# A change to a kernel

A Trainium2 kernel in raw Bass. Each change is traced through the code before it is run; then its result is given, and at the end why.

## The inputs

From the reference program:

~~~python
kernel_name = 'mk_perceiver_d1_seqx_r8_30aa33'
~~~

The reference program's inputs, by name, type and shape:

~~~text
x: float32 [32, 64, 128]
ctx_1024: float32 [32, 1601, 128]
_lenS2: int32 [32]
L0_xattn_Wq: float32 [128, 1024]
L0_xattn_Wk: float32 [128, 1024]
L0_xattn_Wv: float32 [128, 1024]
L0_xattn_Wo: float32 [1024, 128]
L0_xattn_q_norm_w: float32 [64]
L0_xattn_k_norm_w: float32 [64]
L0_attn_w_qkv: float32 [128, 3072]
L0_attn_w_out: float32 [1024, 128]
L0_ffn_w_gate: float32 [384, 128]
L0_ffn_w_up: float32 [384, 128]
L0_ffn_w_down: float32 [128, 384]
~~~

## The kernel

This version passes the check below. Parts that the changes do not touch are left out, as marked.

~~~python
from contextlib import ExitStack
import concourse.bass as bass
from concourse import mybir
F32 = mybir.dt.float32
F32R = mybir.dt.float32r
I32 = mybir.dt.int32
ALU = mybir.AluOpType
ACT = mybir.ActivationFunctionType
AX_X = mybir.AxisListType.X
P = 128
B, L, D = 32, 64, 128
S = 1601
H, HD = 16, 64
HL = H * L
HALF = 512
PAIRS = H // 2
TILES = B * L // P
NC = (S + P - 1) // P
LAST = S - (NC - 1) * P
FF = 384
QBLOCK = 32
EPS = 1e-5
MASKED = -1e30
QMAX = 32767.0
WMAX = 7.0
TINY = 1e-12
ROUND = 12582912.0
SIG_ROUND = 192.0
SIG_MAX = 65535.0 / 65536.0
EXP_LN = "natural_log_exp_and_others"
def rows_of(c):
    return P if c < NC - 1 else LAST
def bc(ap, shape):
    return ap.unsqueeze(2).to_broadcast(shape)
class Turns:
    def __init__(self, sem, slots, per=1):
        self.sem, self.slots, self.per = sem, slots, per
    def start(self, eng):
        eng.sem_inc(self.sem, self.slots * self.per)
    def ended(self, t, steps=None):
        return (t + self.slots) * self.per + (self.per if steps is None else steps)
    def reusable(self, t):
        return t * self.per + self.per
def newton(dve, v, y, t, out, done, base):
    dve.tensor_tensor(t, y, y, ALU.mult).then_inc(done, 1)
    dve.wait_ge(done, base + 1)
    dve.scalar_tensor_tensor(out=t, in0=t, scalar=-0.5, in1=v, op0=ALU.mult, op1=ALU.mult).then_inc(done, 1)
    dve.wait_ge(done, base + 2)
    dve.scalar_tensor_tensor(out=out, in0=t, scalar=1.5, in1=y, op0=ALU.add, op1=ALU.mult).then_inc(done, 1)
def skewed(eng, tiles, ahead, now):
    ahead(0, 0)
    with eng.Fori(0, tiles // 2 - 1) as i:
        for s in range(2):
            ahead(i * 2 + s + 1, 1 - s)
            now(i * 2 + s, s)
    ahead(tiles - 1, 1)
    now(tiles - 2, 0)
    now(tiles - 1, 1)
def as_heads(bank):
    return bank[:, :].rearrange("p (h b l) -> p h b l", h=4, b=2)
def heads_of(part, s, k):
    first = 8 * (k // 2) + k % 2
    rows = part[:, 2 * s:2 * s + 2, :].rearrange("p b (h l) -> p b h l", l=L)
    return rows[:, :, first:first + 7:2, :].rearrange("p b h l -> p h b l")
def turn_of(t, s):
    return (t - s) // 2
# ... lines 67 to 78 left out
        self.rows = 1 <= p <= B
        self.values = 0 <= n - NC - LAG < B * NC
        self.shift = 0 <= n + 1 - NC - LAG < B * NC
        self.finish = p >= 2
LAG = 6
CREDIT = 2 * NC
TURN_AHEAD = NC - 1
KEYS_AHEAD = NC - 2
EARLY = 9
TURN_Q, CARRY_Q = 2, 3
QUERY_STEPS = TILES + CARRY_Q
KEYS_FROM = 5
CHUNK = 4
def each_step(eng, query, step, keys_from=KEYS_FROM):
    for i in range(QUERY_STEPS):
        query(i)
        if 0 <= i - keys_from < NC:
            step(-1, i - keys_from, On(-1, i - keys_from))
    for p in (0, 1):
# ... lines 98 to 105 left out
def slot_of(c, ring):
    return c % ring if c < NC - 1 else ring
def at_step(p, c, ahead):
    return p + (c + ahead) // NC, (c + ahead) % NC
def back(c, ring):
    return NC if c == NC - 1 else ring if c >= ring else ring + 1
def cross_attention(nc, sem, ident, x, ctx_in, Wq, Wk, q_norm_w, k_norm_w, lens, qs, ut_out):
    RING, PRING = 4, 3
    G = HL // P
    UW = D + 1
    with ExitStack() as ctx:
        def sb(name, shape, dt=F32):
            return ctx.enter_context(nc.sbuf_tensor(name, shape, dt))
        def ps(name, shape):
            return ctx.enter_context(nc.psum_tensor(name, shape, F32))
# ... lines 121 to 150 left out
        def early(at, width):
            return t_sb[:, at * HL:at * HL + width]
        xall, xn, xsq = early(0, TILES * D), early(2, TILES * D), early(4, TILES * D)
        xT, q_stat = early(6, 2 * CHUNK * P), early(7, 4 * TILES * H)
        q_ring, q_sq, q_normed, q_turned = early(8, 8 * HL), early(16, 2 * HL), early(18, 2 * HL), early(20, 2 * HL)
# ... lines 156 to 158 left out
        s_ps = [ps(f"s_ps{h}", [P, HALF]) for h in range(2)]
        u_ps = [ps(f"u_ps{k}", [P, HALF]) for k in range(3)]
        x_ps = ps("x_ps", [P, HALF])
        wk_in, w_hi_ready, w_ready, ones_ready = sem("wk_in"), sem("w_hi_ready"), sem("w_ready"), sem("ones_ready")
        x_in = [sem(f"x_in{j}") for j in range(TILES // CHUNK)]
        wq_in, norm_w_in, lens_in, rows_ready = sem("wq_in"), sem("norm_w_in"), sem("lens_in"), sem("rows_ready")
        ident_ready, row_ready, qkw_ready, mask_steps = sem("ident_ready"), sem("row_ready"), sem("qkw_ready"), sem("mask_steps")
        wk_turned, wkT_ready = sem("wk_turned"), sem("wkT_ready")
        ln_steps, ln_var, ln_log, ln_rough, xn_ready = sem("ln_steps"), sem("ln_var"), sem("ln_log"), sem("ln_rough"), sem("xn_ready")
        x_turned, xT_ready = sem("x_turned"), sem("xT_ready")
        q_proj, q_saved, q_squared, q_summed = sem("q_proj"), sem("q_saved"), sem("q_squared"), sem("q_summed")
        q_ms, q_log, q_rough, q_steps = sem("q_ms"), sem("q_log"), sem("q_rough"), sem("q_steps")
        q_normal, q_turn, qT_ready, q_carried = sem("q_normal"), sem("q_turn"), sem("qT_ready"), sem("q_carried")
        q_out_act, q_out_dve = sem("q_out_act"), sem("q_out_dve")
        q_stored = [sem(f"q_stored{s}") for s in range(2)]
        q_hi_ready, q_ready = Turns(sem("q_hi_ready"), 2), Turns(sem("q_ready"), 2)
        stage_in = [sem(f"stage_in{s}") for s in range(RING + 1)]
        q_in, rows_in, ut_stored = sem("q_in"), sem("rows_in"), Turns(sem("ut_stored"), 1, 16)
        turned = Turns(sem("turned"), CREDIT)
        hi_ready = Turns(sem("cT_hi_ready"), CREDIT)
# ... lines 179 to 202 left out
        def half(h):
            return slice(h * HALF, (h + 1) * HALF)
        def part(late):
            return slice(EARLY * H, NC * H) if late else slice(0, EARLY * H)
        def scores_at(p, c, at=0, width=HL):
            return t_sb[0:rows_of(c), bass.ds((p % 2) * (NC * HL) + (c * HL + at), width)]
        @block.sync
        def _(sp):
            def load_stage(p, c):
                s = slot_of(c, RING)
                sp.wait_ge(turned.sem, turned.ended(p * NC + c - back(c, RING)))
                sp.dma_start(stage[0:rows_of(c), s, :],
                             ctx_in[bass.ds(p, 1), c * P:c * P + rows_of(c), :].rearrange("b p d -> (b p) d")
                             ).then_inc(stage_in[s], 16)
            def load_q(p):
                sp.wait_ge(q_ready.sem, q_ready.ended(p - 1))
                for s in range(2):
                    if not isinstance(p, int) or p >= 2:
                        sp.wait_ge(q_stored[s], 8 * TILES)
                    elif s == 0:
                        sp.wait_ge(q_stored[s], 16)
                sp.dma_start(q_plain[:, :], qs[bass.ds(p, 1), :, :].rearrange("b d n -> (b d) n")).then_inc(q_in, 16)
            def load_x(j):
                tokens = x.rearrange("b l d -> (b l) d")[j * CHUNK * P:(j + 1) * CHUNK * P, :]
                sp.dma_start(xall[:, j * CHUNK * D:(j + 1) * CHUNK * D].rearrange("p (t d) -> p t d", d=D),
                             tokens.rearrange("(t p) d -> p t d", p=P)).then_inc(x_in[j], 16)
            def query(i):
                t = i - CARRY_Q
                if t >= 0:
                    sp.wait_ge(q_out_act, 2 * t + 2)
                    sp.wait_ge(q_out_dve, 2 * t + 2)
                    sp.dma_start(qs[2 * t:2 * t + 2, :, :].rearrange("b d n -> d b n"),
                                 carried_out[:, 2 * (t % 2):2 * (t % 2) + 2, :]).then_inc(q_stored[t % 2], 16)
# ... lines 236 to 263 left out
        def _(pool):
            def shift(b, m, c):
                r = rows_of(c)
                if c == 0:
                    pool.wait_ge(best_ready.sem, best_ready.ended(b))
                if c == 0 and isinstance(b, int) and b == 0:
                    for s in range(2):
                        pool.wait_ge(q_stored[s], 8 * TILES)
                pool.wait_ge(valued.sem, valued.ended(m - back(c, PRING)))
                pool.tensor_tensor(probs[0:r, slot_of(c, PRING), :], scores_at(b, c),
                                   best_all[0:r, bass.ds((b % 2) * HL, HL)], ALU.subtract
                                   ).then_inc(shifted.sem, 1)
            def query(i):
                if i < TILES:
                    pool.wait_ge(q_saved, 2 * i + 2)
                    if i >= 2:
                        pool.wait_ge(q_summed, i - 1)
                    q = q_ring[:, (i % 8) * HL:(i % 8 + 1) * HL]
                    pool.tensor_tensor(q_sq[:, (i % 2) * HL:(i % 2 + 1) * HL], q, q, ALU.mult).then_inc(q_squared, 1)
            def split_q_lo(p):
                cols = bass.ds((p % 2) * HL, HL)
                pool.wait_ge(q_hi_ready.sem, q_hi_ready.ended(p))
                pool.tensor_tensor(q_lo[:, cols], q_plain[:, :], q_hi[:, cols], ALU.subtract).then_inc(q_ready.sem, 1)
            def step(p, c, on):
                n = p * NC + c
                if on.queries and c == 10:
                    split_q_lo(p + 1)
                if on.shift:
                    if c > 1 and on.scores:
                        pool.wait_ge(kept.sem, kept.ended(p, c - 1))
                    if c == 0 and on.rows:
                        pool.wait_ge(kept.sem, kept.ended(p - 1))
                    shift(p - 1 if c + 1 >= LAG else p - 2, n + 1 - NC - LAG, (c + 1 - LAG) % NC)
# ... lines 297 to 305 left out
        def _(act):
            def rough_layernorm(j):
                tiles = slice(j * CHUNK, (j + 1) * CHUNK)
                act.wait_ge(ln_var, 2 * j + 2)
                act.activation(x_stat[:, 4, tiles], x_stat[:, 3, tiles], ACT.Ln).then_inc(ln_log, 1)
                act.wait_ge(ln_log, j + 1)
                act.activation(x_stat[:, 4, tiles], x_stat[:, 4, tiles], ACT.Exp, scale=-0.5).then_inc(ln_rough, 1)
            def save_xT(j):
                act.wait_ge(x_turned, j + 1)
                act.activation(xT[:, (j % 2) * HALF:(j % 2 + 1) * HALF], x_ps[:, :], ACT.Copy).then_inc(xT_ready, 1)
            def save_q(t, h):
                act.wait_ge(q_proj, 2 * t + h + 1)
                if h == 0 and t >= 8:
                    act.wait_ge(q_normal, t - 7)
                at = (t % 8) * HL + h * HALF
                act.activation(q_ring[:, at:at + HALF], s_ps[h][:, :], ACT.Copy).then_inc(q_saved, 1)
            def rough_q(t):
                mean, rough = (q_stat[:, (k * TILES + t) * H:(k * TILES + t + 1) * H] for k in (1, 2))
                act.wait_ge(q_ms, t + 1)
                act.activation(rough, mean, ACT.Ln).then_inc(q_log, 1)
                act.wait_ge(q_log, t + 1)
                act.activation(rough, rough, ACT.Exp, scale=-0.5).then_inc(q_rough, 1)
            def save_qT(t, h):
                act.wait_ge(q_turn, 2 * t + h + 1)
                if h == 0 and t >= 2:
                    act.wait_ge(q_carried, 2 * (t - 2) + 2)
                at = (t % 2) * HL + h * HALF
                act.activation(q_turned[:, at:at + HALF], u_ps[h][:, :], ACT.Copy).then_inc(qT_ready, 1)
            def save_even(t, k):
                act.wait_ge(q_carried, 2 * t + k + 1)
                if k == 0 and t >= 2:
                    act.wait_ge(q_stored[t % 2], 16 * (t // 2))
                act.activation(heads_of(carried_out, t % 2, 2 * k), as_heads(u_ps[(2, 1)[k]]),
                               ACT.Copy).then_inc(q_out_act, 1)
            def query(i):
                if i % CHUNK == CHUNK - 1 and i + 1 < TILES:
                    save_xT((i + 1) // CHUNK)
                if 0 <= i - TURN_Q < TILES:
                    save_qT(i - TURN_Q, 0)
                    save_qT(i - TURN_Q, 1)
                if i < TILES:
                    save_q(i, 0)
                if i >= CARRY_Q:
                    save_even(i - CARRY_Q, 0)
                if i < TILES:
                    save_q(i, 1)
                if 1 <= i <= TILES:
                    rough_q(i - 1)
                if i >= CARRY_Q:
                    save_even(i - CARRY_Q, 1)
                if i % CHUNK == 1 and i + 3 < TILES:
                    rough_layernorm((i + 3) // CHUNK)
                if i == 4:
                    act.activation(w_hi[:, :], u_sb[:, :], ACT.Copy).then_inc(w_hi_ready, 1)
            def split_q_hi(p):
                act.wait_ge(q_in, p * 16 + 16)
                act.wait_ge(scored.sem, scored.ended(p * NC - NC - 1))
                act.activation(q_hi[:, bass.ds((p % 2) * HL, HL)], q_plain[:, :], ACT.Copy).then_inc(q_hi_ready.sem, 1)
            def rough_rrms(p, late):
                cols = part(late)
                act.wait_ge(ms_ready.sem, ms_ready.ended(p, late + 1))
                act.activation(y0[:, cols], ms[:, cols], ACT.Ln).then_inc(logged.sem, 1)
                act.wait_ge(logged.sem, logged.ended(p, late + 1))
                act.activation(y0[:, cols], y0[:, cols], ACT.Exp, scale=-0.5).then_inc(y0_ready.sem, 1)
            def split_hi(n, c):
                act.wait_ge(turned.sem, turned.ended(n))
                act.wait_ge(scored.sem, scored.ended(n - NC))
                act.activation(cT_hi[:, c, 0:rows_of(c)], x_ps[:, 0:rows_of(c)], ACT.Copy).then_inc(hi_ready.sem, 1)
            def square(n, c, h):
                if h == 0:
                    act.wait_ge(summed.sem, summed.ended(n - 1))
                act.wait_ge(keys.sem, keys.ended(n, h + 1))
                act.activation(squares[0:rows_of(c), half(h)], k_ps[h][0:rows_of(c), :],
                               ACT.Square).then_inc(squared.sem, 1)
            def save_best(b, h):
                act.wait_ge(best_spread.sem, best_spread.ended(b, h + 1))
                act.activation(best_all[:, bass.ds((b % 2) * HL + h * HALF, HALF)], x_ps[:, :],
                               ACT.Copy).then_inc(best_ready.sem, 1)
            def divide(b):
                for k in range(3):
                    act.wait_ge(inv_ready.sem, inv_ready.ended(b, k + 1))
                    for g in range(3 * k, min(3 * k + 3, G)):
                        at = (g % 3) * UW
                        last = act.activation(u_sb[:, g * P:(g + 1) * P], u_ps[k][:, at:at + D], ACT.Copy,
                                              scale=inv_sum[:, g:g + 1])
                    last.then_inc(u_ready.sem, 1)
            def save_uT(b, h):
                act.wait_ge(u_turned.sem, u_turned.ended(b, h + 1))
                act.wait_ge(ut_stored.sem, ut_stored.ended(b - 1))
                act.activation(uT_sb[:, half(h)], x_ps[:, :], ACT.Copy).then_inc(uT_ready.sem, 1)
            def store_uT(b):
                act.wait_ge(uT_ready.sem, uT_ready.ended(b))
                act.dma_start(ut_out[bass.ds(b, 1), :, :].rearrange("b d n -> (b d) n"),
                              uT_sb[:, :]).then_inc(ut_stored.sem, 16)
# ... lines 400 to 431 left out
            for h in range(2):
                act.wait_ge(wk_turned, h + 1)
                act.activation(wkT[:, half(h)], u_ps[h][:, :], ACT.Copy, scale=qkw[:, 2:3]).then_inc(wkT_ready, 1)
            save_xT(0)
            each_step(act, query, step)
        @block.vector
        def _(dve):
            def layernorm_variance(j):
# ... lines 440 to 442 left out
                dve.wait_ge(x_in[j], 16)
                dve.tensor_reduce(stat[:, 0, :], x3, AX_X, ALU.add).then_inc(ln_steps, 1)
                dve.wait_ge(ln_steps, 7 * j + 1)
                dve.tensor_scalar(stat[:, 1, :], stat[:, 0, :], 1.0 / D, None, ALU.mult).then_inc(ln_steps, 1)
                dve.wait_ge(ln_steps, 7 * j + 2)
                dve.tensor_tensor(xn3, x3, bc(stat[:, 1, :], [P, CHUNK, D]), ALU.subtract).then_inc(ln_steps, 1)
                dve.wait_ge(ln_steps, 7 * j + 3)
                dve.tensor_tensor(xsq3, xn3, xn3, ALU.mult).then_inc(ln_steps, 1)
                dve.wait_ge(ln_steps, 7 * j + 4)
                dve.tensor_reduce(stat[:, 2, :], xsq3, AX_X, ALU.add).then_inc(ln_var, 1)
                dve.wait_ge(ln_var, 2 * j + 1)
                dve.tensor_scalar(stat[:, 3, :], stat[:, 2, :], 1.0 / D, EPS, ALU.mult, ALU.add).then_inc(ln_var, 1)
            def layernorm_scale(j):
                cols = slice(j * CHUNK * D, (j + 1) * CHUNK * D)
                xn3 = xn[:, cols].rearrange("p (t d) -> p t d", d=D)
                stat = x_stat[:, :, j * CHUNK:(j + 1) * CHUNK]
                dve.wait_ge(ln_rough, j + 1)
                newton(dve, stat[:, 3, :], stat[:, 4, :], stat[:, 5, :], stat[:, 0, :], ln_steps, 7 * j + 4)
                dve.wait_ge(ln_steps, 7 * j + 7)
                dve.tensor_tensor(xn3, xn3, bc(stat[:, 0, :], [P, CHUNK, D]), ALU.mult).then_inc(xn_ready, 1)
            def sum_q(t):
                total, mean = (q_stat[:, (k * TILES + t) * H:(k * TILES + t + 1) * H] for k in (0, 1))
                dve.wait_ge(q_squared, t + 1)
                dve.tensor_reduce(total, q_sq[:, (t % 2) * HL:(t % 2 + 1) * HL].rearrange("p (h d) -> p h d", d=HD),
                                  AX_X, ALU.add).then_inc(q_summed, 1)
                dve.wait_ge(q_summed, t + 1)
                dve.tensor_scalar(mean, total, 1.0 / HD, EPS, ALU.mult, ALU.add).then_inc(q_ms, 1)
            def normalize_q(t):
                total, mean, rough, spare = (q_stat[:, (k * TILES + t) * H:(k * TILES + t + 1) * H] for k in range(4))
                dve.wait_ge(q_rough, t + 1)
                newton(dve, mean, rough, spare, total, q_steps, 3 * t)
                dve.wait_ge(q_steps, 3 * t + 3)
                if t >= 2:
                    dve.wait_ge(q_turn, 2 * (t - 2) + 2)
                dve.tensor_tensor(q_normed[:, (t % 2) * HL:(t % 2 + 1) * HL].rearrange("p (h d) -> p h d", d=HD),
                                  q_ring[:, (t % 8) * HL:(t % 8 + 1) * HL].rearrange("p (h d) -> p h d", d=HD),
                                  bc(total, [P, H, HD]), ALU.mult).then_inc(q_normal, 1)
            def save_odd(t, k):
                dve.wait_ge(q_carried, 2 * t + k + 1)
                if k == 0 and t >= 2:
                    dve.wait_ge(q_stored[t % 2], 16 * (t // 2))
                dve.tensor_copy(heads_of(carried_out, t % 2, 2 * k + 1), as_heads(u_ps[(0, 2)[k]])).then_inc(q_out_dve, 1)
            def make_mask():
                dve.wait_ge(lens_in, 16)
                dve.wait_ge(row_ready, 1)
                dve.tensor_copy(len_f[:, :], len_i[:, :]).then_inc(mask_steps, 1)
                dve.tensor_copy(row[:, :], row_i[:, :]).then_inc(mask_steps, 1)
                dve.wait_ge(mask_steps, 2)
                dve.tensor_tensor(mask[:, :].rearrange("p (b c) -> p b c", c=NC),
                                  row[:, :].unsqueeze(1).to_broadcast([P, B, NC]),
                                  bc(len_f[:, :], [P, B, NC]), ALU.is_ge).then_inc(mask_steps, 1)
                dve.wait_ge(mask_steps, 3)
                dve.tensor_scalar(mask[:, :], mask[:, :], MASKED, None, ALU.mult).then_inc(mask_steps, 1)
            def query(i):
                if 1 <= i <= TILES:
                    sum_q(i - 1)
                if i >= CARRY_Q:
                    save_odd(i - CARRY_Q, 0)
                if 1 <= i <= TILES:
                    normalize_q(i - 1)
                if i >= CARRY_Q:
                    save_odd(i - CARRY_Q, 1)
                if i == 0:
                    for j in range(2 * NC):
                        dve.memset(rows1[:, j * UW + D:j * UW + D + 1], 1.0).then_inc(ones_ready, 1)
                    dve.memset(ssq[:, :], 0.0).then_inc(ssq_clear, 1)
                    dve.wait_ge(ssq_clear, 1)
                    make_mask()
                if i % CHUNK == 1 and i + 3 < TILES:
                    layernorm_variance((i + 3) // CHUNK)
                if i % CHUNK == 2 and i + 2 < TILES:
                    layernorm_scale((i + 2) // CHUNK)
                if i == 4:
                    dve.wait_ge(w_hi_ready, 1)
                    dve.tensor_tensor(w_lo[:, :], u_sb[:, :], w_hi[:, :], ALU.subtract).then_inc(w_ready, 1)
            def split_lo(n, c):
                r = rows_of(c)
                dve.wait_ge(hi_ready.sem, hi_ready.ended(n))
                dve.tensor_tensor(cT_lo[:, c, 0:r], x_ps[:, 0:r], cT_hi[:, c, 0:r],
                                  ALU.subtract).then_inc(lo_ready.sem, 1)
            def sum_squares(n, c):
                r = rows_of(c)
                dve.wait_ge(squared.sem, squared.ended(n))
                dve.tensor_reduce(ssq[0:r, c * H:(c + 1) * H], squares[0:r, :].rearrange("p (h d) -> p h d", d=HD),
                                  AX_X, ALU.add).then_inc(summed.sem, 1)
            def mean_squares(p, n, late):
                cols = part(late)
                dve.wait_ge(summed.sem, summed.ended(n))
                dve.tensor_scalar(ms[:, cols], ssq[:, cols], 1.0 / HD, EPS, ALU.mult, ALU.add
                                  ).then_inc(ms_ready.sem, 1)
            def refine_rrms(p, late):
                cols = part(late)
                dve.wait_ge(y0_ready.sem, y0_ready.ended(p, late + 1))
                newton(dve, ms[:, cols], y0[:, cols], tmp[:, cols], rrms[:, cols], rrms_ready.sem,
                       rrms_ready.ended(p, 3 * late))
            def scale(p, n, c, h):
# ... lines 539 to 542 left out
                if h == 0:
                    dve.wait_ge(rrms_ready.sem, rrms_ready.ended(p, 6 if c >= EARLY else 3))
                    dve.wait_ge(shifted.sem, shifted.ended(n - 2 * NC))
                dve.wait_ge(scored.sem, scored.ended(n, h + 1))
                dve.scalar_tensor_tensor(
# ... lines 548 to 550 left out
                    in1=bc(rrms[0:r, c * H + h * H // 2:c * H + (h + 1) * H // 2], [r, H // 2, L]),
                    op0=ALU.add, op1=ALU.mult).then_inc(scaled.sem, 1)
            def keep_best(p, n, c):
                r = rows_of(c)
                dve.wait_ge(scaled.sem, scaled.ended(n))
                if c == 1:
                    dve.wait_ge(best_turned.sem, best_turned.ended(p - 1))
                else:
                    dve.wait_ge(kept.sem, kept.ended(p, c - 1))
                so_far = scores_at(p, 0) if c == 1 else best[0:r, :]
                dve.tensor_tensor(best[0:r, :], so_far, scores_at(p, c), ALU.max).then_inc(kept.sem, 1)
            def best_of_columns(b, h):
                dve.wait_ge(best_turned.sem, best_turned.ended(b, h + 1))
                dve.tensor_reduce(best_row[:, 4 * h:4 * h + 4], x_ps[:, :].rearrange("p (g s) -> p g s", s=P),
                                  AX_X, ALU.max).then_inc(best_row_ready.sem, 1)
            def invert_sums(b):
                dve.wait_ge(valued.sem, valued.ended(b * NC + NC - 1))
                for k in range(3):
                    groups = min(3, G - 3 * k)
                    dve.reciprocal(inv_sum[:, 3 * k:3 * k + groups], u_ps[k][:, D:(groups - 1) * UW + D + 1:UW]
                                   ).then_inc(inv_ready.sem, 1)
# ... lines 572 to 606 left out
        def _(pe):
            def product(out, c, hi, lo):
                r = rows_of(c)
                pe.matmul(out, cT_hi[:, c, 0:r], hi, start=True, stop=False)
                pe.matmul(out, cT_hi[:, c, 0:r], lo, start=False, stop=False)
                return pe.matmul(out, cT_lo[:, c, 0:r], hi, start=False, stop=True)
            def turn_x(j):
                pe.wait_ge(xn_ready, j + 1)
                if j >= 2:
                    pe.wait_ge(lo_ready.sem, lo_ready.ended(j * CHUNK - 1 - KEYS_FROM - 2))
                for g in range(CHUNK):
                    at = (j * CHUNK + g) * D
                    last = pe.transpose(x_ps[:, g * P:(g + 1) * P], xn[:, at:at + D], ident[:, :])
                last.then_inc(x_turned, 1)
            def project_q(t, h):
                if h == 0 and t % CHUNK == 0:
                    pe.wait_ge(xT_ready, t // CHUNK + 1)
                if t == 0:
                    pe.wait_ge(wq_in, 16)
                else:
                    pe.wait_ge(q_saved, 2 * (t - 1) + h + 1)
                at = t % (2 * CHUNK) * P
                pe.matmul(s_ps[h][:, :], xT[:, at:at + P], wq[:, half(h)], start=True, stop=True).then_inc(q_proj, 1)
            def turn_q(t):
                pe.wait_ge(q_normal, t + 1)
                for h in range(2):
                    if t >= 2:
                        pe.wait_ge(q_out_dve if h == 0 else q_out_act, 2 * (t - 2) + 1 + h)
                    for g in range(4):
                        at = (t % 2) * HL + (4 * h + g) * P
                        last = pe.transpose(u_ps[h][:, g * P:(g + 1) * P], q_normed[:, at:at + P], ident[:, :])
                    last.then_inc(q_turn, 1)
            def carry_q(t, k):
                pe.wait_ge(qT_ready, min(2 * (t + 1) + k + 1, 2 * TILES))
                if k == 1:
                    pe.wait_ge(q_out_act, 2 * t + 1)
                elif t >= 1:
                    pe.wait_ge(q_out_dve, 2 * t)
# ... lines 645 to 652 left out
            def query(i):
                if i % CHUNK == CHUNK - 1 and i + 1 < TILES:
                    turn_x((i + 1) // CHUNK)
                if 0 <= i - TURN_Q < TILES:
                    turn_q(i - TURN_Q)
                if i < TILES:
                    project_q(i, 0)
                if i >= CARRY_Q:
                    carry_q(i - CARRY_Q, 0)
                if i < TILES:
                    project_q(i, 1)
                if i >= CARRY_Q:
                    carry_q(i - CARRY_Q, 1)
                if i % CHUNK == CHUNK - 1 and i + 1 < TILES:
                    pe.wait_ge(xT_ready, (i + 1) // CHUNK + 1)
                if i == KEYS_FROM - 1:
                    pe.wait_ge(w_ready, 1)
                    pe.wait_ge(ones_ready, 2 * NC)
            def turn(p, n, c):
                s, r = slot_of(c, RING), rows_of(c)
                uses = p * ((NC - 1) // RING) + (c // RING + 1) if s < RING else p + 1
                pe.wait_ge(stage_in[s], uses * 16)
                pe.wait_ge(lo_ready.sem, lo_ready.ended(n - 1))
                pe.transpose(x_ps[:, 0:r], stage[0:r, s, :], ident[0:r, 0:r]).then_inc(turned.sem, 1)
            def project(n, c):
                pe.wait_ge(lo_ready.sem, lo_ready.ended(n))
                for h in range(2):
                    pe.wait_ge(squared.sem, squared.ended(n - 1, h + 1))
                    product(k_ps[h][0:rows_of(c), :], c, w_hi[:, half(h)], w_lo[:, half(h)]).then_inc(keys.sem, 1)
            def score(p, n, c):
                if c == 0:
                    pe.wait_ge(q_ready.sem, q_ready.ended(p))
                if c == 0 and isinstance(p, int) and p == 0:
                    pe.wait_ge(q_saved, 2 * TILES)
                for h in range(2):
                    pe.wait_ge(scaled.sem, scaled.ended(n - 1, h + 1))
                    cols = bass.ds((p % 2) * HL + h * HALF, HALF)
                    product(s_ps[h][0:rows_of(c), :], c, q_hi[:, cols], q_lo[:, cols]).then_inc(scored.sem, 1)
            def turn_best(b, h):
                if h == 0:
                    pe.wait_ge(kept.sem, kept.ended(b))
                for g in range(4):
                    at = (4 * h + g) * P
                    last = pe.transpose(x_ps[:, g * P:(g + 1) * P], best[:, at:at + P], ident[:, :])
                last.then_inc(best_turned.sem, 1)
            def spread_best(b, h):
                for g in range(4):
                    last = pe.transpose(x_ps[:, g * P:(g + 1) * P],
                                        best_row[:, 4 * h + g:4 * h + g + 1].to_broadcast([P, P]), ident[:, :])
                last.then_inc(best_spread.sem, 1)
            def turn_u(b, h):
                pe.wait_ge(u_ready.sem, u_ready.ended(b))
                for g in range(4):
                    at = (4 * h + g) * P
                    last = pe.transpose(x_ps[:, g * P:(g + 1) * P], u_sb[:, at:at + P], ident[:, :])
                last.then_inc(u_turned.sem, 1)
# ... lines 709 to 721 left out
            def step(p, c, on):
# ... lines 723 to 739 left out
                if (on.rows and c < 4) or (on.finish and c in (LAG + 1, LAG + 2)):
                    pe.wait_ge(lo_ready.sem, lo_ready.ended(n + TURN_AHEAD if on.turn else B * NC - 1))
                if on.rows and c in (0, 1):
                    turn_best(p - 1, c)
# ... lines 744 to 759 left out
    def __init__(self, eng, sem):
        self.eng, self.sem, self.n = eng, sem, 0
    def __call__(self, instruction):
        self.n += 1
        instruction.then_inc(self.sem, 1)
        self.eng.wait_ge(self.sem, self.n)
def layernorm(link, dve, src, out, squares, stat, var_ready, inv_rough, done):
# ... lines 767 to 771 left out
    link(dve.tensor_reduce(stat[:, 2, :], squares, AX_X, ALU.add))
    dve.tensor_scalar(stat[:, 3, :], stat[:, 2, :], 1.0 / D, EPS, ALU.mult, ALU.add).then_inc(var_ready, 1)
    dve.wait_ge(inv_rough, 1)
    link(dve.tensor_tensor(stat[:, 5, :], stat[:, 4, :], stat[:, 4, :], ALU.mult))
    link(dve.scalar_tensor_tensor(out=stat[:, 5, :], in0=stat[:, 5, :], scalar=-0.5, in1=stat[:, 3, :],
                                  op0=ALU.mult, op1=ALU.mult))
    link(dve.scalar_tensor_tensor(out=stat[:, 5, :], in0=stat[:, 5, :], scalar=1.5, in1=stat[:, 4, :],
                                  op0=ALU.add, op1=ALU.mult))
    dve.tensor_tensor(out, out, bc(stat[:, 5, :], full), ALU.mult).then_inc(done, 1)
def rough_inverse_root(act, v, y, ready, logged, done):
    act.wait_ge(ready, 1)
    act.activation(y, v, ACT.Ln).then_inc(logged, 1)
    act.wait_ge(logged, 1)
    act.activation(y, y, ACT.Exp, scale=-0.5).then_inc(done, 1)
def quantize_weights(dve, link, w, ws, done):
    w3 = w[:, :].rearrange("p (b i) -> p b i", i=QBLOCK)
    blocks = [P, 3 * FF // QBLOCK, QBLOCK]
    link(dve.tensor_reduce(ws[:, 0, :], w3, AX_X, ALU.max, apply_absolute_value=True))
    link(dve.tensor_scalar(ws[:, 1, :], ws[:, 0, :], 1.0 / WMAX, TINY, ALU.mult, ALU.max))
    link(dve.reciprocal(ws[:, 2, :], ws[:, 1, :]))
    link(dve.tensor_tensor(w3, w3, bc(ws[:, 2, :], blocks), ALU.mult))
    link(dve.tensor_scalar(w[:, :], w[:, :], ROUND, -ROUND, ALU.add, ALU.add))
    dve.tensor_tensor(w3, w3, bc(ws[:, 1, :], blocks), ALU.mult).then_inc(done, 1)
def self_attention(nc, sem, ident, x2, ffn_w, x, ut, Wv, Wo, w_qkv, w_out, w_gate, w_up, w_down):
    with ExitStack() as ctx:
        def sb(name, shape, dt=F32):
            return ctx.enter_context(nc.sbuf_tensor(name, shape, dt))
        def ps(name):
            return ctx.enter_context(nc.psum_tensor(name, [P, HALF], F32))
# ... lines 801 to 822 left out
        total = sb("a_total", [P, 2, H])
# ... lines 824 to 860 left out
        def four(buf, s, k):
            first = 8 * (k // 2) + k % 2
            return buf[:, s, :].rearrange("p (h j) -> p h j", j=P)[:, first:first + 7:2, :]
        def half(h):
            return slice(h * HALF, (h + 1) * HALF)
# ... lines 866 to 884 left out
        def _(pool):
# ... lines 886 to 894 left out
            def place(t, s):
                pool.wait_ge(y_turned.sem, y_turned.reusable(t))
                pool.tensor_copy(ys[:, s, :], y[:, bass.ds(t * D, D)]).then_inc(y_slot, 1)
            def norm(t, s):
                pool.wait_ge(inv_ready.sem, inv_ready.ended(t))
                p3 = pr[:, s, :].rearrange("p (h j) -> p h j", j=P)
                pool.tensor_tensor(p3, p3, bc(inv[:, s, :], [P, H, P]), ALU.mult).then_inc(normed.sem, 1)
            skewed(pool, TILES, place, norm)
        @block.scalar
        def _(act):
# ... lines 905 to 907 left out
            for h in range(2):
                act.wait_ge(wv_turned, h + 1)
                act.activation(wvT[:, half(h)], work[h][:, :], ACT.Copy).then_inc(wv_saved, 1)
            for k, bank in enumerate((sc[0], sc[1], tp[0], tp[1])):
                act.wait_ge(wvo_ps, k + 1)
                first = 8 * (k // 2) + k % 2
                act.activation(wvo[:, :].rearrange("p (h o) -> p h o", o=D)[:, first:first + 7:2, :],
                               bank[:, :].rearrange("p (h o) -> p h o", o=D), ACT.Copy).then_inc(wvo_ready, 1)
            with act.Fori(0, TILES // 2) as i:
                for s in range(2):
                    t = i * 2 + s
                    act.wait_ge(summed.sem, summed.ended(t))
                    act.wait_ge(sum_turned.sem, sum_turned.reusable(t))
                    act.activation(sumT[:, s, :], ov[s][:, 0:P], ACT.Copy).then_inc(sum_saved.sem, 1)
            rough_inverse_root(act, stat[:, 3, :], stat[:, 4, :], var_ready, logged, inv_rough)
            def copy_pT(t):
                act.wait_ge(o_ps.sem, o_ps.ended(t - 1))
                for k in range(4):
                    act.wait_ge(p_ps.sem, p_ps.ended(t, k + 1))
                    act.activation(pT[:, half(k)], tp[k % 2][:, :], ACT.Copy).then_inc(pT_ready.sem, 1)
            def ahead(t, s):
                act.wait_ge(sc_ps.sem, sc_ps.reusable(t))
                for k in range(2):
                    act.wait_ge(qk_ps.sem, qk_ps.ended(t, k + 3))
                    act.activation(kT[:, s, half(k)], work[(k + 1) % 2][:, :], ACT.Copy).then_inc(k_ready.sem, 1)
                if not isinstance(t, int) or t > 0:
                    copy_pT(t - 1)
# ... lines 935 to 943 left out
        def _(dve):
# ... lines 945 to 951 left out
            with dve.Fori(0, TILES // 2) as i:
                for s in range(2):
                    t = i * 2 + s
                    cols = bass.ds(t * D, D)
                    dve.wait_ge(sum_turned.sem, sum_turned.ended(t))
                    dve.tensor_tensor(x1[:, cols], tp[s][:, 0:D], x1[:, cols], ALU.add).then_inc(added.sem, 1)
            dve.wait_ge(added.sem, added.ended(TILES - 1))
            layernorm(link, dve, x3, y3, sq3, stat, var_ready, inv_rough, y_ready)
            dve.wait_ge(causal_ready, 3)
            def invert(t, s):
                dve.wait_ge(exps.sem, exps.ended(t))
                dve.reciprocal(inv[:, s, :], total[:, s, :]).then_inc(inv_ready.sem, 1)
            def copy_yT(t, s):
                dve.wait_ge(y_turned.sem, y_turned.ended(t))
                dve.wait_ge(v_ps.sem, v_ps.reusable(t))
                dve.tensor_copy(yT[:, s, :], work[0][:, 0:P]).then_inc(yT_ready, 1)
            def copy_v(t, s, h):
                dve.wait_ge(v_ps.sem, v_ps.ended(t, h + 1))
                dve.tensor_copy(v[:, s, half(h)], work[(h + 1) % 2][:, :]).then_inc(v_ready.sem, 1)
            def ahead(t, s):
# ... lines 972 to 980 left out
                for k in range(4):
                    dve.wait_ge(sc_ps.sem, sc_ps.ended(t, k + 1))
                    dve.scalar_tensor_tensor(
                        out=four(pr, s, k), in0=sc[k % 2][:, :].rearrange("p (h j) -> p h j", j=P),
                        scalar=HD ** -0.5, in1=causal[:, :].unsqueeze(1).to_broadcast([P, 4, P]),
                        op0=ALU.mult, op1=ALU.add).then_inc(masked.sem, 1)
                    if k == 1:
                        copy_v(t, s, 1)
# ... lines 989 to 993 left out
            def now(t, s):
                dve.wait_ge(out_ps.sem, out_ps.ended(t - 1))
                for h in range(2):
                    dve.wait_ge(o_ps.sem, o_ps.ended(t, h + 1))
                    dve.tensor_copy(oT[:, half(h)], ov[h][:, :]).then_inc(oT_ready.sem, 1)
                if not isinstance(t, int):
                    copy_yT(t + 2, s)
                dve.wait_ge(out_ps.sem, out_ps.ended(t))
                cols = bass.ds(t * D, D)
                dve.tensor_tensor(x2[:, cols], tp[0][:, 0:D], x1[:, cols], ALU.add).then_inc(x2_ready.sem, 1)
            def last_too(t, s):
                if isinstance(t, int) and t == TILES - 1:
                    invert(t, s)
                now(t, s)
# ... lines 1008 to 1010 left out
        def _(pe):
# ... lines 1012 to 1028 left out
            def sum_heads(t, s):
                pe.wait_ge(uT_in[s], turn_of(t, s) * 16 + 16)
                pe.wait_ge(sum_saved.sem, sum_saved.reusable(t))
                u4 = uT[:, s, :].rearrange("p (b h l) -> p b h l", b=2, l=L)
                for h in range(H):
                    last = pe.matmul(ov[s][:, 0:P], wvo[:, h * D:(h + 1) * D], u4[:, :, h, :],
                                     start=(h == 0), stop=(h == H - 1))
                last.then_inc(summed.sem, 1)
            def turn_sum(t, s):
                pe.wait_ge(sum_saved.sem, sum_saved.ended(t))
                pe.wait_ge(added.sem, added.reusable(t))
                pe.transpose(tp[s][:, 0:P], sumT[:, s, :], ident[:, :]).then_inc(sum_turned.sem, 1)
            skewed(pe, TILES, sum_heads, turn_sum)
            def turn_y(t, s):
                pe.wait_ge(y_slot, t + 1)
                pe.wait_ge(v_ready.sem, v_ready.ended(t - 1))
                pe.transpose(work[0][:, 0:P], ys[:, s, :], ident[:, :]).then_inc(y_turned.sem, 1)
            def project_v(t, s, h):
                pe.wait_ge(k_ready.sem, k_ready.ended(t, h + 1))
                at = 2 * H * HD + h * HALF
                pe.matmul(work[(h + 1) % 2][:, :], yT[:, s, :], wqkv[:, at:at + HALF],
                          start=True, stop=True).then_inc(v_ps.sem, 1)
            def ahead(t, s):
# ... lines 1052 to 1064 left out
                for k in range(2):
                    pe.wait_ge(masked.sem, masked.ended(t - 1) if k == 0 else masked.ended(t, 2))
                    for j in range(4):
                        for odd in range(2):
# ... lines 1069 to 1104 left out
def ffn(nc, sem, ident, x2, w, out):
    KI = FF // P
    TOK = B * L
    Q = TOK // HALF
    N = KI * Q
    RB = 6
    with ExitStack() as ctx:
        def sb(name, shape, dt=F32):
            return ctx.enter_context(nc.sbuf_tensor(name, shape, dt))
# ... lines 1114 to 1126 left out
        bank = [ctx.enter_context(nc.psum_tensor(f"f_bank{i}", [P, HALF], F32)) for i in range(8)]
# ... lines 1128 to 1145 left out
        Z, GATE, UP, SILU, O = range(5)
        def chunk(n):
            at = n % KI * TOK + n // KI * HALF
            return slice(at, at + HALF)
        def on_pool(n):
            return n % KI == KI - 1
        def round_up(eng, i, tensor, cols):
            return eng.tensor_scalar(tensor[:, cols], tensor[:, cols], peak[:, i, 1:2], ROUND, ALU.mult, ALU.add)
        def scale_back(eng, i, tensor, cols):
            return eng.tensor_scalar(tensor[:, cols], tensor[:, cols], -ROUND, peak[:, i, 2:3], ALU.add, ALU.mult)
        def quantize_o(eng, name):
            mine = [n for n in range(N) if on_pool(n) == (name == "pool")]
            for j, n in enumerate(mine):
                round_up(eng, O, gate, chunk(n)).then_inc(o_rounded[name], 1)
                eng.wait_ge(o_rounded[name], j + 1)
                scale_back(eng, O, gate, chunk(n)).then_inc(o_quantized[name], 1)
        @block.sync
        def _(sp):
            o3 = out.rearrange("b l d -> (b l) d").rearrange("(t p) d -> p t d", p=P)
            for k in range(Q):
                sp.wait_ge(res_ready, k + 1)
                sp.dma_start(o3[:, 4 * k:4 * k + 4, :],
                             res[:, k * HALF:(k + 1) * HALF].rearrange("p (t d) -> p t d", d=D)).then_inc(stored, 16)
            sp.wait_ge(stored, Q * 16)
        @block.scalar
        def _(act):
            act.preload_act_table_set(EXP_LN)
            for k in range(3):
                act.wait_ge(w_turned, k + 1)
                to = (wT[:, 0:HALF], wT[:, HALF:2 * FF], wdT[:, :])[k]
                act.activation(to, bank[k][:, 0:(HALF, 2 * FF - HALF, KI * D)[k]], ACT.Copy).then_inc(w_saved, 1)
            rough_inverse_root(act, stat[:, 3, :], stat[:, 4, :], var_ready, logged, inv_rough)
            act.preload_act_table_set("sigmoid_and_others")
# ... lines 1179 to 1191 left out
            def quantize_sigmoid(n):
                pool.wait_ge(sig_ready, n + 1)
                pool.tensor_scalar(sig[:, chunk(n)], sig[:, chunk(n)], SIG_ROUND, SIG_ROUND + SIG_MAX,
                                   ALU.add, ALU.min).then_inc(sig_quantized, 1)
# ... lines 1196 to 1231 left out
            def take_maximum(i, n, source, done):
                dve.tensor_reduce(parts[:, i, n:n + 1], source, AX_X, ALU.max, apply_absolute_value=True).then_inc(done, 1)
# ... lines 1234 to 1281 left out
            def global_peak(i):
                pe.wait_ge(peak_part, i + 1)
                pe.transpose(bank[7][0:1, 0:P], peak[:, i, 0:1], ident[:, :]).then_inc(peak_turned, 1)
                pe.wait_ge(peak_one, i + 1)
                pe.matmul(bank[7][:, P:P + 1], ones[:, :], one[0:1, i:i + 1], start=True, stop=True).then_inc(peak_spread, 1)
# ... lines 1287 to 1321 left out
def perceiver_layer(nc, x, ctx_in, lens, xWq, xWk, xWv, xWo, q_norm_w, k_norm_w, w_qkv, w_out, w_gate, w_up, w_down, out):
    with ExitStack() as ctx:
        def sem(name):
            return ctx.enter_context(nc.semaphore(name))
        def scratch(name):
            return nc.dram_tensor(name, (B, D, HL), F32, kind="Internal").ap()
        qs, ut = scratch("queries"), scratch("u_transposed")
        ident = ctx.enter_context(nc.sbuf_tensor("ident", [P, P], F32))
        cross_attention(nc, sem, ident, x, ctx_in, xWq, xWk, q_norm_w, k_norm_w, lens, qs, ut)
        x2 = ctx.enter_context(nc.sbuf_tensor("x2", [P, TILES * D], F32))
        ffn_w = ctx.enter_context(nc.sbuf_tensor("ffn_w", [P, 3 * FF], F32))
        self_attention(nc, sem, ident, x2, ffn_w, x, ut, xWv, xWo, w_qkv, w_out, w_gate, w_up, w_down)
        ffn(nc, sem, ident, x2, ffn_w, out)
_INS = ["x", "ctx_1024", "_lenS2", "L0_xattn_Wq", "L0_xattn_Wk", "L0_xattn_Wv", "L0_xattn_Wo", "L0_xattn_q_norm_w",
        "L0_xattn_k_norm_w", "L0_attn_w_qkv", "L0_attn_w_out", "L0_ffn_w_gate", "L0_ffn_w_up", "L0_ffn_w_down"]
def kernel(**inputs):
# ... lines 1338 to 1343 left out
    for name in _INS:
        a = _np.ascontiguousarray(inputs[name])
        arrays[f"in_{name}"] = a
        args.append(nc.dram_tensor(f"in_{name}", a.shape, _mybir.dt.from_np(a.dtype), kind="ExternalInput").ap())
    args.append(nc.dram_tensor("out_x", (B, L, D), F32, kind="ExternalOutput").ap())
# ... lines 1349 to 1351 left out
~~~

## The check

Each version is built for the chip and then run in the instruction-level simulator with its race detector on. The run must end, and the outputs must be finite and agree with the reference within bounds. A version can fail by a data race, a semaphore race, a deadlock, NaN or inf, wrong values, a read of memory that it has not written, or a refusal by the build. The simulator fills memory that was never written with NaN and refuses most reads of bytes that still belong to an earlier tile. The race detector takes semaphore waits and drains, with what follows from them, as order. Queue order serves between TensorE's matmuls and transposes, except in the row-tile case below; on another engine it does not order a compute instruction's write after an earlier compute instruction's read, whatever the distance. It also counts as data races, when nothing orders them, two engines on one PSUM bank and 32-partition quadrant, reads included; two matmuls from different row tiles of one tiling mode into one bank and quadrant; and two Pool instructions in which different Q7 cores both read or both write the same 16 partitions, the cores being counted from each operand's start partition. A wait on an engine's compute instruction covers its earlier compute instructions. Most reads of SBUF or PSUM bytes last written under another tensor's name are refused, padding included.

## Change 1, to the kernel above

~~~diff
--- before.py
+++ after.py
@@ -85,7 +85,7 @@
 TURN_AHEAD = NC - 1
 KEYS_AHEAD = NC - 2
 EARLY = 9
-TURN_Q, CARRY_Q = 2, 3
+NORMAL_Q, TURN_Q, CARRY_Q = 2, 3, 4
 QUERY_STEPS = TILES + CARRY_Q
 KEYS_FROM = 5
 CHUNK = 4
@@ -166,7 +166,8 @@
         wk_turned, wkT_ready = sem("wk_turned"), sem("wkT_ready")
         ln_steps, ln_var, ln_log, ln_rough, xn_ready = sem("ln_steps"), sem("ln_var"), sem("ln_log"), sem("ln_rough"), sem("xn_ready")
         x_turned, xT_ready = sem("x_turned"), sem("xT_ready")
-        q_proj, q_saved, q_squared, q_summed = sem("q_proj"), sem("q_saved"), sem("q_squared"), sem("q_summed")
+        q_proj, q_squared, q_summed = sem("q_proj"), sem("q_squared"), sem("q_summed")
+        q_saved = [sem(f"q_saved{h}") for h in range(2)]
         q_ms, q_log, q_rough, q_steps = sem("q_ms"), sem("q_log"), sem("q_rough"), sem("q_steps")
         q_normal, q_turn, qT_ready, q_carried = sem("q_normal"), sem("q_turn"), sem("qT_ready"), sem("q_carried")
         q_out_act, q_out_dve = sem("q_out_act"), sem("q_out_dve")
@@ -273,13 +274,27 @@
                 pool.tensor_tensor(probs[0:r, slot_of(c, PRING), :], scores_at(b, c),
                                    best_all[0:r, bass.ds((b % 2) * HL, HL)], ALU.subtract
                                    ).then_inc(shifted.sem, 1)
+            def normalize_q(t):
+                total, mean, rough, spare = (q_stat[:, (k * TILES + t) * H:(k * TILES + t + 1) * H] for k in range(4))
+                pool.wait_ge(q_rough, t + 1)
+                pool.tensor_tensor(spare, rough, rough, ALU.mult).then_inc(q_steps, 1)
+                pool.wait_ge(q_steps, 4 * t + 1)
+                pool.tensor_tensor(spare, spare, mean, ALU.mult).then_inc(q_steps, 1)
+                pool.wait_ge(q_steps, 4 * t + 2)
+                pool.tensor_scalar(spare, spare, -0.5, 1.5, ALU.mult, ALU.add).then_inc(q_steps, 1)
+                pool.wait_ge(q_steps, 4 * t + 3)
+                pool.tensor_tensor(total, spare, rough, ALU.mult).then_inc(q_steps, 1)
+                pool.wait_ge(q_steps, 4 * t + 4)
+                for h in range(2):
+                    pool.wait_ge(q_saved[h], t + 1)
+                if t >= 2:
+                    pool.wait_ge(q_turn, 2 * (t - 2) + 2)
+                pool.tensor_tensor(q_normed[:, (t % 2) * HL:(t % 2 + 1) * HL].rearrange("p (h d) -> p h d", d=HD),
+                                  q_ring[:, (t % 8) * HL:(t % 8 + 1) * HL].rearrange("p (h d) -> p h d", d=HD),
+                                  bc(total, [P, H, HD]), ALU.mult).then_inc(q_normal, 1)
             def query(i):
-                if i < TILES:
-                    pool.wait_ge(q_saved, 2 * i + 2)
-                    if i >= 2:
-                        pool.wait_ge(q_summed, i - 1)
-                    q = q_ring[:, (i % 8) * HL:(i % 8 + 1) * HL]
-                    pool.tensor_tensor(q_sq[:, (i % 2) * HL:(i % 2 + 1) * HL], q, q, ALU.mult).then_inc(q_squared, 1)
+                if 0 <= i - NORMAL_Q < TILES:
+                    normalize_q(i - NORMAL_Q)
             def split_q_lo(p):
                 cols = bass.ds((p % 2) * HL, HL)
                 pool.wait_ge(q_hi_ready.sem, q_hi_ready.ended(p))
@@ -313,12 +328,21 @@
             def save_xT(j):
                 act.wait_ge(x_turned, j + 1)
                 act.activation(xT[:, (j % 2) * HALF:(j % 2 + 1) * HALF], x_ps[:, :], ACT.Copy).then_inc(xT_ready, 1)
-            def save_q(t, h):
-                act.wait_ge(q_proj, 2 * t + h + 1)
-                if h == 0 and t >= 8:
+            def save_q(t):
+                act.wait_ge(q_proj, 2 * t + 1)
+                if t >= 8:
                     act.wait_ge(q_normal, t - 7)
-                at = (t % 8) * HL + h * HALF
-                act.activation(q_ring[:, at:at + HALF], s_ps[h][:, :], ACT.Copy).then_inc(q_saved, 1)
+                at = (t % 8) * HL
+                act.activation(q_ring[:, at:at + HALF], s_ps[0][:, :], ACT.Copy).then_inc(q_saved[0], 1)
+            def square_q(t, h):
+                if h == 0 and t >= 2:
+                    act.wait_ge(q_summed, t - 1)
+                if h == 0:
+                    act.wait_ge(q_proj, 2 * t + 1)
+                else:
+                    act.wait_ge(q_saved[1], t + 1)
+                at = (t % 2) * HL + h * HALF
+                act.activation(q_sq[:, at:at + HALF], s_ps[h][:, :], ACT.Square).then_inc(q_squared, 1)
             def rough_q(t):
                 mean, rough = (q_stat[:, (k * TILES + t) * H:(k * TILES + t + 1) * H] for k in (1, 2))
                 act.wait_ge(q_ms, t + 1)
@@ -344,11 +368,12 @@
                     save_qT(i - TURN_Q, 0)
                     save_qT(i - TURN_Q, 1)
                 if i < TILES:
-                    save_q(i, 0)
+                    save_q(i)
+                    square_q(i, 0)
                 if i >= CARRY_Q:
                     save_even(i - CARRY_Q, 0)
                 if i < TILES:
-                    save_q(i, 1)
+                    square_q(i, 1)
                 if 1 <= i <= TILES:
                     rough_q(i - 1)
                 if i >= CARRY_Q:
@@ -462,21 +487,17 @@
                 dve.tensor_tensor(xn3, xn3, bc(stat[:, 0, :], [P, CHUNK, D]), ALU.mult).then_inc(xn_ready, 1)
             def sum_q(t):
                 total, mean = (q_stat[:, (k * TILES + t) * H:(k * TILES + t + 1) * H] for k in (0, 1))
-                dve.wait_ge(q_squared, t + 1)
+                dve.wait_ge(q_squared, 2 * t + 2)
                 dve.tensor_reduce(total, q_sq[:, (t % 2) * HL:(t % 2 + 1) * HL].rearrange("p (h d) -> p h d", d=HD),
                                   AX_X, ALU.add).then_inc(q_summed, 1)
                 dve.wait_ge(q_summed, t + 1)
                 dve.tensor_scalar(mean, total, 1.0 / HD, EPS, ALU.mult, ALU.add).then_inc(q_ms, 1)
-            def normalize_q(t):
-                total, mean, rough, spare = (q_stat[:, (k * TILES + t) * H:(k * TILES + t + 1) * H] for k in range(4))
-                dve.wait_ge(q_rough, t + 1)
-                newton(dve, mean, rough, spare, total, q_steps, 3 * t)
-                dve.wait_ge(q_steps, 3 * t + 3)
-                if t >= 2:
-                    dve.wait_ge(q_turn, 2 * (t - 2) + 2)
-                dve.tensor_tensor(q_normed[:, (t % 2) * HL:(t % 2 + 1) * HL].rearrange("p (h d) -> p h d", d=HD),
-                                  q_ring[:, (t % 8) * HL:(t % 8 + 1) * HL].rearrange("p (h d) -> p h d", d=HD),
-                                  bc(total, [P, H, HD]), ALU.mult).then_inc(q_normal, 1)
+            def save_q(t):
+                dve.wait_ge(q_proj, 2 * t + 2)
+                if t >= 8:
+                    dve.wait_ge(q_normal, t - 7)
+                at = (t % 8) * HL + HALF
+                dve.tensor_copy(q_ring[:, at:at + HALF], s_ps[1][:, :]).then_inc(q_saved[1], 1)
             def save_odd(t, k):
                 dve.wait_ge(q_carried, 2 * t + k + 1)
                 if k == 0 and t >= 2:
@@ -498,8 +519,8 @@
                     sum_q(i - 1)
                 if i >= CARRY_Q:
                     save_odd(i - CARRY_Q, 0)
-                if 1 <= i <= TILES:
-                    normalize_q(i - 1)
+                if i < TILES:
+                    save_q(i)
                 if i >= CARRY_Q:
                     save_odd(i - CARRY_Q, 1)
                 if i == 0:
@@ -624,7 +645,8 @@
                 if t == 0:
                     pe.wait_ge(wq_in, 16)
                 else:
-                    pe.wait_ge(q_saved, 2 * (t - 1) + h + 1)
+                    pe.wait_ge(q_saved[h], t)
+                    pe.wait_ge(q_squared, 2 * t - 1 + h)
                 at = t % (2 * CHUNK) * P
                 pe.matmul(s_ps[h][:, :], xT[:, at:at + P], wq[:, half(h)], start=True, stop=True).then_inc(q_proj, 1)
             def turn_q(t):
@@ -683,7 +705,9 @@
                 if c == 0:
                     pe.wait_ge(q_ready.sem, q_ready.ended(p))
                 if c == 0 and isinstance(p, int) and p == 0:
-                    pe.wait_ge(q_saved, 2 * TILES)
+                    pe.wait_ge(q_saved[0], TILES)
+                    pe.wait_ge(q_saved[1], TILES)
+                    pe.wait_ge(q_squared, 2 * TILES)
                 for h in range(2):
                     pe.wait_ge(scaled.sem, scaled.ended(n - 1, h + 1))
                     cols = bass.ds((p % 2) * HL + h * HALF, HALF)
~~~

### Trace

1. Hunks in order.
 - Constants: NORMAL_Q=2, TURN_Q=3, CARRY_Q=4, so QUERY_STEPS=20 (TILES=16, NC=13).
 - `q_saved` becomes two semaphores.
 - Pool: the square leaves; `normalize_q` arrives (q_stat, q_steps by 4, q_ring, q_normed, q_normal).
 - ACT: `save_q` copies only `s_ps[0]`; `square_q` reads `s_ps[h]` and writes q_sq.
 - ACT `query`: new order of calls.
 - DVE: `sum_q` waits for 2t+2; `normalize_q` leaves; `save_q` copies `s_ps[1]`.
 - PE: `project_q` waits for q_saved[h] and q_squared; the first `score` waits for all three counts.

2. Constants. The carry used to follow the turn by one iteration (3-2), and still does (4-3). `carry_q(t,k)` waits for qT_ready 2(t+1)+k+1. At i=10, PE runs turn_q(7), then carry_q(6,0) waits for 15, which is save_qT(7,0), reached by ACT at the head of its iteration 10. The last: carry_q(15,1) at i=19 waits for min(34,32)=32, met by save_qT(15) at i=18. The key steps end at i=17, so the two last query iterations carry no step(-1). That agrees with `0 <= i - keys_from < NC`.

3. q_saved increments. `q_saved[0]` is raised only by the ACT copy and `q_saved[1]` only by the DVE copy, once per tile, so t+1 means tile t. q_squared is raised only by ACT, in order (0,0),(0,1),(1,0), so the h=0 square of t-1 is number 2t-1 and the h=1 square number 2t. `pe.wait_ge(q_squared, 2 * t - 1 + h)` gives exactly these. ScalarE is strict FIFO, so a count names one instruction.

4. Can PE overwrite s_ps early, or can two engines meet in one bank? s_ps[0] is read by ACT only, copy and square. s_ps[1] is read by DVE, then by ACT: `act.wait_ge(q_saved[1], t + 1)` puts the square after the copy. At t=1,h=1 PE waits for q_saved[1]>=1 and q_squared>=2: both readers are finished. At t=15,h=0: q_saved[0]>=15 and q_squared>=29. Each s_ps is 512 fp32, one full bank, so DVE on s_ps[1] beside ACT on s_ps[0] does not collide. square_q(t,1) has no q_proj wait of its own, but DVE waited for q_proj 2t+2 before the copy whose increment ACT awaits.

5. q_sq. Writer ACT at t into half t%2; the earlier reader is the DVE reduce of t-2. `act.wait_ge(q_summed, t - 1)`: t-1 reduces done means tiles 0..t-2. At t=2 that is 1. The h=1 square follows on the same queue after that wait. The reduce waits for 2t+2, both squares. Ordered both ways.

6. q_ring. ACT writes columns 0:512 of the slot, DVE 512:1024; Pool reads after `q_saved[h]` >= t+1 for both. Slot reuse: at t=8 both writers wait for q_normal>=1, normalisation 0 complete, and it is now the only reader. At t=15 they wait for 8, tile 7. The removed Pool square takes with it waits for q_saved and q_summed; the former is present again in normalize_q, the latter in square_q.

7. Pool normalize_q on itself. spare=rough²; wait 4t+1; spare*=mean; wait 4t+2; -0.5·spare+1.5; wait 4t+3; total=spare·rough; wait 4t+4; product. Every dependent pair has a wait, including in-place ones. q_steps now has Pool as sole raiser: t=0 gives 4, and t=1 waits for 5, 6, 7, 8. Values: y(1.5-0.5·v·y²), the same Newton step. q_stat holds 4·16·16=1024 columns, one distinct set per tile, so nothing is reused.
 total is written over what DVE read for mean: that read raises q_ms, ACT waits on q_ms, raises q_rough, and Pool waits on q_rough. mean, made by DVE, is covered by the same chain.

8. Operand rules. Pool touches only SBUF here; the PSUM reads are on ACT and DVE. Pool tensor_scalar with two immediates and tensor_tensor with `bc(...)` have legal forms, as in `quantize_sigmoid` and `norm`. All Pool operands start at partition 0, so each Q7 core stays on its own partitions. Square is used in the same table set by `square`.

9. q_normed. Pool writes half t%2 after q_turn 2(t-2)+2, both turn halves of t-2; PE reads after q_normal t+1. Good at t=2 (q_turn 2) and t=15 (28).

10. Do the attention scores overwrite early regions still in use? scores for p=0 cover t_sb columns 0 to 13·HL, including q_stat at 7 and q_ring from 8. DVE `scale` writes there, while the reader of q_ring is now Pool. That covers Pool's reads and writes. q_ring and q_sq writes are covered by the new score waits 16, 16, 32. q_sq's DVE reader is closed by DVE's own wait for q_summed 16. The moved read stays safe.

11. Deadlock, a middle trip i=10.
 - PE: turn_q(7) needs q_normal 8, Pool iteration 9; that needs rough_q(7), ACT iteration 8.
 - ACT: save_qT(7), save_q(10) (q_proj 21, q_normal 3), square_q(10,0) needs q_summed 9, from DVE iteration 9. save_even(6,0) needs carry_q(6,0).
 - square_q(10,1) needs DVE save_q(10), which follows save_odd(6,0) (carry_q(6,0)) and needs q_proj 22. project_q(10,1) needs q_saved[1]>=10 and q_squared>=20, all from iteration 9.
 - carry_q(6,1) needs q_out_act 13, save_even(6,0), which ACT issues before square_q(10,1). save_odd(6,1) then follows.
 - rough_q(9) needs sum_q(9), at the head of DVE iteration 10, on q_squared 20 from ACT iteration 9.
 No cycle.

12. First trip. DVE now blocks in query(0) on q_proj 2 before the memsets and mask. project_q(0,*) needs xT_ready 1 and wq_in, both from the prefix; PE needs ones_ready only at i=4. No printed line makes query 0's projection depend on those memsets.

13. Pool in step(-1,10), at i=15, waits in split_q_lo(0) for ACT's split_q_hi(0), while normalize_q(14) and (15) are still ahead at i=16, 17. Formerly Pool had no query work after i=15. ACT's iteration 15 needs q_turn of tile 12, normalised at Pool iteration 14; its iteration 16 needs tile 13, normalised in Pool's query(15), before the blocking step. So the half is reachable if ACT issues it at c=11. The place in ACT's step is left out; c=12 would close a cycle. split_q_hi's q_in needs q_stored[0]>=16, tile 0. This remains the one unseen order.

14. u_ps. turn_q waits for q_out of tile t-2, carries of t-2 being one iteration before: at i=10, q_out_dve 11 and q_out_act 12 from tile 5, carried at i=9. Later value products follow shift, which waits for both q_stored at 128. q_stored counts stay unambiguous since the saves of t wait for 16·(t//2). One semaphore more and no memory added; the total of semaphores cannot be formed from the printed lines.

15. Weighing: no fault found. The riskiest new access is Pool's read of q_ring beneath the later scores, closed by turn_q's wait on q_normal ahead of every score. The residual doubt is the unseen place of split_q_hi. The version is expected to pass.

Verdict before the run: it passes the check (chance of passing: 87 in 100).

### Result

The version failed with a data race.

~~~text
PsumBankConflict: PSUM bank conflict (core 0): PE WRITE(u_ps0) and the earlier Activation READ(u_ps0) both use PSUM bank 4, partitions 0-31, and nothing orders them: the earlier instruction is Activation instruction #22 and engine PE is only synchronized with Activation instructions through #21.
Prior Instruction I-974 : ACT Activation wait:S[q_turn]>=1 out=[dt.float32@scores_set+20480:[[26624, 128], [1, 512]]] in=[dt.float32@u_ps0_set:[[512, 128], [1, 512]], 0, 1, 0] func=ActivationFunctionType.Copy  update:S[qT_ready]++1
Current Instruction I-3891 :  PE Matmult wait:S[q_normal]>=2 out=[dt.float32@u_ps0_set:[[512, 128], [1, 128]]] in=[dt.float32@ident_set:[[128, 128], [1, 128]], dt.float32@scores_set+19456:[[26624, 128], [1, 128]]] start_tensor_calc=True stop_tensor_calc=True is_transpose=True tile_size=(128, 128) tile_position=(0, 0) 
~~~

## Trying a fix

The message sets PE's transpose into `u_ps0`, waiting for `q_normal` 2, against ACT instruction #22, which waits for `q_turn` 1: `turn_q(1)` against `save_qT(0, 0)`. PE knows ACT only through #21. Before the change, ACT ran `save_qT(0, ...)` and then `rough_q(1)` in iteration 2, so `q_normal` 2 covered the copies. `TURN_Q` = 3 moves the copies to iteration 3, after `rough_q(1)`. Bank `u_ps[1]` has the same hole. From t = 2 on, `carry_q(t-2, k)` has already waited for `qT_ready` 2(t-1)+k+1, so only t = 1 is bare. A repair must put both copies of tile 0 before `turn_q(1)`. A `qT_ready` wait of h + 1 there keeps the new iteration offsets; restoring `TURN_Q` would undo the change.

~~~diff
--- before.py
+++ after.py
@@ -655,4 +655,6 @@
                     if t >= 2:
                         pe.wait_ge(q_out_dve if h == 0 else q_out_act, 2 * (t - 2) + 1 + h)
+                    elif t == 1:
+                        pe.wait_ge(qT_ready, h + 1)
                     for g in range(4):
                         at = (t % 2) * HL + (4 * h + g) * P
~~~

`qT_ready` 1 and 2 name the two ACT copies of tile 0, so each bank is free before tile 1 is turned. ACT reaches them in iteration 3 from `turn_q(0)`, while PE waits in iteration 4, so no cycle arises. No semaphore or memory is added. The other printed bank reuses have explicit waits. The remaining risk is the unseen place of `split_q_hi`, which could block Pool in `split_q_lo(0)`, or another order that rested on the old schedule in left-out lines. Chance of passing: 87 in 100.

The patched version passed the check.

The run confirms that the missing order was ACT's copies of tile 0; it was a simulator run, not one on a chip. The wait cures the fault and gives up only the overlap of each half of `turn_q(1)` with the copy out of the same bank. "A repair must put both copies of tile 0 before `turn_q(1)`" asks for too much: each copy need only precede the transposes into its own bank, which is what the wait for `h + 1` orders. Restoring `TURN_Q` and `CARRY_Q` together would take back a part, leaving the moved Pool work.

## Why change 1 failed

A wait orders a bank's overwrite after a read only if the awaited chain passes through the reader itself or an instruction that follows it in the reader's queue. `turn_q` has no bank wait outside `if t >= 2`.

A chip is exposed too: the Trainium skill's PSUM page says a TensorE write beside a ScalarE read in one bank and quadrant raises `PSUM_COLLISION` and mostly gives the reader wrong data.

The trace in hindsight. Step 14 is where it went wrong: "turn_q waits for q_out of tile t-2", tested only at i=10. The guard `if t >= 2` leaves tiles 0 and 1 without that wait, and the step never asked what orders the second use of `u_ps[h]`.

Step 2 treated the shift of the constants as harmless because the carry still follows the turn by one iteration. It did not compare the turn with `rough_q(i - 1)`, which did not move.

Step 9 traced q_normal as protection for q_normed, but not as an order PE had before the change on ACT's copy at t=1. Step 12, the first trip, looked at query(0) alone.

Listing ACT's calls for iterations 2 and 3 from the printed `query` would have exposed the gap. The counts that steps 2, 11 and 14 give for their chosen trips hold; the choice of trips was the weakness.

To carry over. When a change moves one pipeline stage by an iteration, check each reuse of a buffer or PSUM bank that has no wait of its own, such as the first one where an `if t >= 2` guard skips the wait, and recompute whether the wait that covered it indirectly still reaches the reader or a later instruction in that engine's issue order.
